# A change to a kernel

A Trainium2 kernel in raw Bass. Each change is traced through the code before it is run; then its result is given, and at the end why.

## The inputs

From the reference program:

~~~python
kernel_name = 'mk_seq_preln_d1_jaxref_r8_c4ad2c'
~~~

The reference program's inputs, by name, type and shape:

~~~text
L0_attn_x: float32 [8, 512, 128]
L0_attn_Wq: float32 [128, 16, 64]
L0_attn_bq: float32 [16, 64]
L0_attn_Wk: float32 [128, 16, 64]
L0_attn_bk: float32 [16, 64]
L0_attn_Wv: float32 [128, 16, 64]
L0_attn_bv: float32 [16, 64]
L0_attn_Wo: float32 [16, 64, 128]
L0_attn_bo: float32 [128]
L0_attn_gamma: float32 [128]
L0_attn_beta: float32 [128]
L0_ffn_router_w: float32 [64, 128]
L0_ffn_e_bias: float32 [64]
L0_ffn_Wg: float32 [64, 128, 64]
L0_ffn_Wu: float32 [64, 128, 64]
L0_ffn_Wd: float32 [64, 64, 128]
L0_ffn_SWg: float32 [128, 128]
L0_ffn_SWu: float32 [128, 128]
L0_ffn_SWd: float32 [128, 128]
~~~

## The kernel

This version passes the check below. Parts that the changes do not touch are left out, as marked.

~~~python
from contextlib import ExitStack
import concourse.bass as bass
from concourse import mybir
P = 128
F32 = mybir.dt.float32
F16 = mybir.dt.float16
BF16 = mybir.dt.bfloat16
ALU = mybir.AluOpType
ACT = mybir.ActivationFunctionType
AX = mybir.AxisListType
B, S, D = 8, 512, 128
H, K = 16, 64
HP = H // 2
PAIRS = B * HP
QT = S // P
TOK = B * S
NT = TOK // P
E, G, TOPG, TOPK = 64, 8, 4, 8
EG = E // G
EP = E // 2
EXPERT = 64
TILES = EP + 1
ROUTE_SCALE = 2.5
LN_EPS, POST_EPS = 1e-5, 1e-3
ROW_SCALE = 1024.0
EXP_SHIFT = 5.0
Q1, Q2, K1, K2 = range(4)
ZQH, ZQL, ZKH, ZKL = range(4)
UNROLL = HP
ST_BANK = (0, 1, 2, 0, 1, 2, 0, 1)
ST_FREE = (-1, 0, -2, 1, 2, 3, 4, 5)
FIRST, LOOP_END = 12, 52
ROUTE_0 = 56
DVE_0 = {0: (1,), 1: (2,), 2: (3,), 9: (7,), 10: (8,), 15: (12,), 21: (16,), 22: (17,), 23: (18, 19), 24: (20, 21),
         25: (22, 23), 26: (24,), 27: (25,), 28: (26,), 29: (27,), 30: (28,)}
POOL_0 = {0: (1,), 2: (2,), 3: (3,), 7: (6,), 10: (8,), 20: (14,)}
ACT_0 = {5: (4,), 6: (5,), 12: (9,), 13: (10,), 15: (11,), 19: (14,), 31: (30,)}
PE_0 = {15: (8,), 19: (11,), 31: (27,)}
DVE_N = {1: (1,), 2: (2,), 3: (3,), 8: (7,), 9: (8,), 15: (12,), 19: (16,), 20: (17,), 21: (18, 19), 22: (20, 21),
         23: (22, 23), 24: (24,), 25: (25,), 26: (26,), 27: (27,), 28: (28,)}
POOL_N = {3: (3,), 5: (2,), 6: (6,), 9: (8,), 17: (14,)}
ACT_N = {5: (4,), 6: (5,), 11: (9,), 12: (10,), 14: (11,), 17: (14,), 30: (30,)}
PE_N = {11: (8,), 14: (11,), 27: (27,)}
PE_TAIL_UP = {2: ((64, 0),), 3: ((64, 1),), 4: ((64, 2), (64, 3))}
PE_TAIL = {2: ((65, 0),), 5: ((65, 3),)}
ACT_TAIL = {2: ((64, 0),), 5: ((65, 0),)}
DVE_TAIL = {2: ((64, 1),), 3: ((64, 3),), 4: ((65, 0),), 6: ((65, 1),), 9: ((66, 0),)}
def layer(nc, x, Wq, bq, Wk, bk, Wv, bv, Wo, bo, gamma, beta, router_w, e_bias,
          Wg, Wu, Wd, SWg, SWu, SWd, out):
    with ExitStack() as ctx:
        def sem(name):
            return ctx.enter_context(nc.semaphore(name))
        ARENA = 53200
        arena = ctx.enter_context(nc.sbuf_tensor("arena", [P, ARENA], F32))
        top = [0]
        def take(words, at=None):
            if at is None:
                at = top[0]
                top[0] += words
                assert top[0] <= ARENA, top[0]
            return arena[:, at:at + words]
        def f16(ap):
            return ap.bitcast(F16)
# ... lines 64 to 95 left out
        rden = take(2 * QT).rearrange("p (r t) -> p r t", r=2)
        w_raw = take(2 * 3 * P).rearrange("p (r k n) -> p r k n", r=2, k=3)
        raw_q, raw_k = (take(H * K, num_at + i * H * K) for i in range(2))
        raw_v, raw_o = (take(H * K, num_at + i * H * K) for i in (4, 5))
        bv_rows = take(HP * P, num_at + 6 * H * K).rearrange("p (n c) -> p n c", n=HP)
        router_raw = take(D, num_at + 7 * H * K)
        bo_b = take(D, num_at + 7 * H * K + D)
        row_scale = take(S, num_at + 7 * H * K + 2 * D)
        stat = take(8 * NT).rearrange("p (k t) -> p k t", k=8)
        half_pow_a = take(NT)
        def tiles4(ap):
            return ap.rearrange("p (t d) -> p t d", t=QT)
        dead = (B - 1) * S // 2
        top[0] = xT_hi_at
        xin, x2 = [tiles4(take(S))], [tiles4(take(S))]
        ya = tiles4(take(S))
        bn, mean_var = tiles4(take(QT * 6)), tiles4(take(QT * 2))
        veps, rstd, total, share, nmean, shift = (take(QT) for _ in range(6))
        tri = take(G * G)
        assert top[0] <= xT_hi_at + dead
        top[0] = xT_lo_at
        xf = tiles4(take(S))
        fT_hi, fT_lo = ([f16(take(S // 2))] for _ in range(2))
        coef_rows = [take(S)[0:E, :]]
        scores = tiles4(take(QT * E))
        assert top[0] <= xT_lo_at + dead
        top[0] = wqkv_at
        work1, work2, work3, work4 = (take(QT * E) for _ in range(4))
        sfc = tiles4(take(QT * E))
        assert top[0] <= wqkv_at + 4 * (H * K // 2)
        top[0] = stack_at
        coef_b = take(4 * S).rearrange("p (r q) -> p r q", r=4)
        xin.append(tiles4(take(S)))
        x2.append(tiles4(take(S)))
        for ring in (fT_hi, fT_lo):
            ring.append(f16(take(S // 2)))
        top[0] = stack_at + 2 * 2 * 4 * S // 2
# ... lines 133 to 138 left out
        coef_hbm = [nc.dram_tensor(f"coef_rows{i}", (E, S), F32, kind="Internal").ap() for i in range(2)]
        bank = [ctx.enter_context(nc.psum_tensor(f"bank{i}", [P, 1024], F32)) for i in range(4)]
# ... lines 141 to 180 left out
        maxrow = sem("maxrow")
        scores_t = sem("scores_t")
        exp_done = sem("exp_done")
        lo_pool = sem("lo_pool")
# ... lines 185 to 195 left out
        rstd_done = sem("rstd_done")
        scaled = sem("scaled")
        gained = sem("gained")
        x2_done = sem("x2_done")
        c_var = sem("c_var")
        xf_done = sem("xf_done")
        tr_c = sem("tr_c")
        tr_c_hi = sem("tr_c_hi")
        tr_c_lo = sem("tr_c_lo")
        logits = sem("logits")
        sigm = sem("sigm")
        coef = sem("coef")
        sfc_done = sem("sfc_done")
        coef_t = sem("coef_t")
        coef_sb = sem("coef_sb")
        route_step = sem("route_step")
        coef_out = sem("coef_out")
        coef_in = [sem(f"coef_in{i}") for i in range(4)]
        tri_done = sem("tri_done")
        g_ps = sem("g_ps")
        u_ps = sem("u_ps")
        silu_done = sem("silu_done")
        prod_done = sem("prod_done")
        hid_done = sem("hid_done")
        hid_hi_done = sem("hid_hi_done")
        hid_lo_done = sem("hid_lo_done")
        down_done = sem("down_done")
        y_copied = sem("y_copied")
        y_back = sem("y_back")
        out_ready = sem("out_ready")
        out_sent = sem("out_sent")
        def bank_c(m):
            return ps_proj if isinstance(m, int) and m == 0 else ps_turn
        def max_bank(pair, q):
            return (bank[2], bank[0], bank[1], bank[2])[q] if isinstance(pair, int) and pair == 0 else bank[2]
        def proj_bank(t, which):
            return ps8[1] if isinstance(t, int) and (t, which) == (0, 1) else ps_proj
        def block_0_at(parts, p, s):
            return parts.get((p - ROUTE_0) * 4 + s, ()) if isinstance(p, int) and p < PAIRS else ()
        def tail(run, pieces):
            for p, s in pieces:
                run(p, p % HP, p // HP, (s,))
        def wait(eng, s, value):
            if isinstance(value, int) and value <= 0:
                return
            eng.wait_ge(s, value)
        def upto(value, most):
            return min(value, most) if isinstance(value, int) else value
        def valid(pair, off=0):
            return not isinstance(pair, int) or 0 <= pair + off < PAIRS
        def steps(run, eng):
            for p in range(-3, FIRST):
                run(p, p % UNROLL, p // HP)
            with eng.Fori(0, (LOOP_END - FIRST) // UNROLL) as i:
                for u in range(UNROLL):
                    run(i * UNROLL + (FIRST + u), (FIRST + u) % UNROLL, i + (FIRST + u) // HP)
            for p in range(LOOP_END, PAIRS):
                run(p, p % UNROLL, p // HP)
        def batch_of(u, batch, off):
            return (u + off) % HP, batch + (u + off) // HP
        def blocks(eng, run):
            run(0, 0, False)
            with eng.Fori(0, B // 2 - 1) as i:
                run(i * 2 + 1, 1, False)
                run(i * 2 + 2, 0, False)
            run(B - 1, 1, True)
        block = ctx.enter_context(nc.Block())
        @block.sync
        def _(sp):
            xv = x.rearrange("b (t p) d -> p (b t) d", p=P)
            def vector(dst, src, done):
                with nc.allow_non_contiguous_dma(reason="small vectors"):
                    sp.dma_start(dst, src.rearrange("h k -> (h k)").rearrange("(n p) -> p n", p=P)).then_inc(done, 16)
# ... lines 269 to 274 left out
            def load_rest():
                sp.dma_start(raw_v, Wv.rearrange("d h k -> d (h k)")).then_inc(in_vo, 16)
                sp.dma_start(raw_o.rearrange("p (n c) -> p n c", n=HP),
                             Wo.rearrange("h k d -> (h k) d").rearrange("(n p) d -> p n d", p=P)).then_inc(in_vo, 16)
                vector(bv_c, bv, in_rest)
                for dst, src in ((gamma_b, gamma), (beta_b, beta), (bo_b, bo), (ebias_b, e_bias)):
                    sp.dma_start(dst, src.partition_broadcast(P)).then_inc(in_rest, 16)
                sp.dma_start(router_raw[0:E, :], router_w).then_inc(in_rest, 16)
                for n, src in enumerate((SWg, SWu, SWd)):
                    sp.dma_start(w_raw[:, 0, n, :], src).then_inc(w_in[0], 16)
            xb = x.rearrange("b (t p) d -> b p t d", p=P)
            ov = out.rearrange("b (t p) d -> b p t d", p=P)
            def rows(n):
                return slice(n, n + 1) if isinstance(n, int) else bass.ds(n, 1)
            def load_x(m, r):
                sp.dma_start(xin[r], xb[rows(m)].rearrange("o p t d -> p (o t) d")).then_inc(x_in[r], 16)
            def run(p, u, batch):
                t = p + 3
                if valid(t):
                    wait(sp, scores_t, 8 * p)
                    if isinstance(p, int) and p == ROUTE_0:
                        load_x(0, 0)
                    r, z, odd = (u + 3) % 4, (u + 3) % 2, (u + 3) % 2
                    sp.wait_ge(qk_lo, 2 * t + 2)
                    for h in range(2):
                        a = flat[h * K:(h + 1) * K, z, :, :]
                        high, low = stack[0:K, r, h, :, :], stack[K:P, r, h, :, :]
                        sp.dma_start(high[:, Q1:Q2 + 1, :], a[:, ZQH:ZQH + 1, :].broadcast_to([K, 2, S])).then_inc(stacked[odd], 16)
                        sp.dma_start(high[:, K1:K2 + 1, :], a[:, ZKH:ZKL + 1, :]).then_inc(stacked[odd], 16)
                        sp.dma_start(low[:, Q1:K1 + 1:2, :], a[:, ZQL:ZKH + 1, :]).then_inc(stacked[odd], 16)
                if isinstance(p, int) and p == -3:
                    load_rest()
                w = p + 2
                if u % 2 == 0 and (not isinstance(w, int) or 0 <= w < PAIRS):
                    v, vb = batch_of(u, batch, 2)
                    tile, r = vb * (HP // 2) + v // 2 + 1, (v // 2 + 1) % 2
# ... lines 311 to 318 left out
            def send(n, r):
                sp.wait_ge(out_ready, n + 1)
                sp.dma_start(ov[rows(n)].rearrange("o p t d -> p (o t) d"), x2[r]).then_inc(out_sent, 16)
            def run_block(n, r, last):
                later = not isinstance(n, int) or n > 0
                sp.wait_ge(coef_sb, n + 1)
                sp.dma_start(coef_hbm[r], coef_rows[r]).then_inc(coef_out, 16)
                if not later:
                    sp.wait_ge(scores_t, 8 * (PAIRS - 2))
                sp.wait_ge(coef_out, n * 16 + 16)
                for k in range(1, TILES):
# ... lines 330 to 333 left out
                    for h in range(2):
                        sp.dma_start(coef_b[h * EXPERT:(h + 1) * EXPERT, (k - 1) % 4, :],
                                     coef_hbm[r][2 * k - 2 + h:2 * k - 1 + h, :].broadcast_to([EXPERT, S])
                                     ).then_inc(coef_in[(k - 1) % 4], 16)
                    if k == 2 and not last:
                        load_x(n + 1, 1 - r)
                    if k == 8 and later:
# ... lines 341 to 345 left out
        def _(pool):
            pool.memset(ident, 0.0).then_inc(pool_const, 1)
            pool.wait_ge(pool_const, 1)
            pool.affine_select(out=ident, in_=ident, compare_op=ALU.not_equal, fill=1.0, base=0,
                               pattern=[[-1, P]], channel_multiplier=1).then_inc(pool_const, 1)
            pool.memset(row_scale, ROW_SCALE).then_inc(pool_const, 1)
            pool.memset(v_hi[:, :, :, :, K:K + 1], 1.0).then_inc(pool_const, 1)
            pool.memset(half_pow, -0.5).then_inc(pool_const, 1)
            pool.memset(half_pow_a, -0.5).then_inc(pool_const, 1)
            pool.wait_ge(pool_const, 6)
            pool.memset(negmax, 0.0).then_inc(negmax_zero, 1)
            def deviations(tiles, counted):
                pool.wait_ge(dve_step, counted)
                pool.tensor_tensor(stat[:, 1, tiles], stat[:, 6, tiles], half_pow_a[:, tiles], ALU.pow).then_inc(a_rstd, 1)
            deviations(slice(0, QT), A_VAR0)
            pool.wait_ge(in_rest, 6 * 16)
            for n in range(HP):
                pool.tensor_copy(bv_rows[:, n, :], bv_c[:, n:n + 1].broadcast_to([P, P])).then_inc(bv_spread, 1)
            deviations(slice(QT, NT), A_VAR1)
            def route(m, r, k):
                if k == 1 and isinstance(m, int) and m == 0:
                    pool.wait_ge(scores_t, 8 * ROUTE_0)
                    pool.memset(tri, 1.0).then_inc(tri_done, 1)
                    pool.wait_ge(tri_done, 1)
                    pool.affine_select(out=tri.rearrange("p (g h) -> p g h", g=G), in_=tri.rearrange("p (g h) -> p g h", g=G),
                                       compare_op=ALU.is_gt, fill=0.0, base=0, pattern=[[1, G], [-1, G]],
                                       channel_multiplier=0).then_inc(tri_done, 1)
                if k in (3, 8):
                    pool.wait_ge(c_var, m * 2 + (1 if k == 3 else 2))
                    pool.tensor_tensor(rstd, veps, half_pow, ALU.pow).then_inc(rstd_pow, 1)
                    pool.wait_ge(rstd_pow, m * 2 + (1 if k == 3 else 2))
                    pool.tensor_tensor(shift, nmean, rstd, ALU.mult).then_inc(rstd_done, 1)
                if k == 6:
                    pool.wait_ge(scaled, m + 1)
                    pool.tensor_tensor(ya, ya, gamma_b.unsqueeze(1).broadcast_to([P, QT, D]), ALU.mult).then_inc(gained, 1)
                    wait(pool, out_sent, (m - 1) * 16)
                    pool.wait_ge(xbeta, m + 1)
                    pool.wait_ge(gained, m + 1)
                    pool.tensor_tensor(x2[r], ya, xin[r], ALU.add).then_inc(x2_done, 1)
                if k == 14:
                    pool.wait_ge(sigm, m + 1)
                    if isinstance(m, int) and m == 0:
                        pool.wait_ge(qk_proj, 2 * PAIRS)
                    pool.tensor_tensor(sfc, scores, ebias_b.unsqueeze(1).broadcast_to([P, QT, E]),
                                       ALU.add).then_inc(sfc_done, 1)
                if k == 2:
                    count = m // 2 + 1 if isinstance(m, int) else block_i[0] + 2
                    pool.wait_ge(x_in[r], count * 16)
                    pool.tensor_tensor(xin[r], xin[r],
                                       beta_b.unsqueeze(1).broadcast_to([P, QT, D]), ALU.add).then_inc(xbeta, 1)
            def run(p, u, batch):
                def lo(s):
                    for h in range(2):
                        pool.wait_ge(exp_done, 8 * p + 2 * s + h + 1)
                        if s == 0 and h == 0:
                            wait(pool, ctx_ps, 2 * (p - 2) + 2)
                        for q in (slice(0, S // 2), slice(S // 2, S)):
                            last = pool.tensor_tensor(num_lo[:, u % 2, s, h, q], num[:, u % 2, s, h, q],
                                                      num_hi[:, u % 2, s, h, q, 1], ALU.subtract)
                    last.then_inc(lo_pool, 1)
# ... lines 406 to 419 left out
                for s in range(4):
                    if valid(p):
                        lo(s)
                    for k in block_0_at(POOL_0, p, s):
                        route(0, 0, k)
                if not isinstance(p, int) or -2 <= p - u % 2 < PAIRS:
                    split_weights()
            steps(run, pool)
            def tile(t, r):
                pool.wait_ge(hid_hi_done, t + 1)
                wait(pool, down_done, t - 5)
                for q in range(2):
                    at = slice(q * S // 2, (q + 1) * S // 2)
                    last = pool.tensor_tensor(hid_lo[:, r, at], hid[:, r, at], hid_hi[:, r, at], ALU.subtract)
                last.then_inc(hid_lo_done, 1)
            block_i = [None]
            def run_block(n, r, last):
                for k in range(1, TILES if last else TILES + 1):
                    if not last:
                        for part in POOL_N.get(k, ()):
                            route(n + 1, 1 - r, part)
                    tile(n * TILES + k, (r * TILES + k) % 6)
# ... lines 442 to 449 left out
        def _(act):
            n_act = [0]
            def step(ins):
                ins.then_inc(act_step, 1)
                n_act[0] += 1
# ... lines 455 to 464 left out
            def hi_block(n):
                act.wait_ge(tr_a, n + 1)
                nc.scalar.activation(xT_hi[:, n * S:(n + 1) * S], ps_proj if n else ps8[0], ACT.Copy).then_inc(tr_a_hi, 1)
# ... lines 468 to 489 left out
            def route(m, r, k):
                if k in (4, 5):
                    act.wait_ge(rstd_done, m * 2 + 1)
                    for t in ((0, 1) if k == 4 else (2, 3)):
                        last = nc.scalar.activation(ya[:, t, :], ya[:, t, :], ACT.Identity,
                                                    bias=shift[:, t:t + 1], scale=rstd[:, t:t + 1])
                    if k == 5:
                        last.then_inc(scaled, 1)
                if k in (9, 10):
                    act.wait_ge(rstd_done, m * 2 + 2)
                    for t in ((0, 1) if k == 9 else (2, 3)):
                        last = nc.scalar.activation(xf[:, t, :], x2[r][:, t, :], ACT.Identity,
                                                    bias=shift[:, t:t + 1], scale=rstd[:, t:t + 1])
                    if k == 10:
                        last.then_inc(xf_done, 1)
                if k == 11:
                    act.wait_ge(tr_c, m + 1)
                    nc.scalar.activation(fT_hi[r], bank_c(m), ACT.Copy).then_inc(tr_c_hi, 1)
                if k == 14:
                    act.wait_ge(logits, m + 1)
                    nc.scalar.activation(scores, bank_c(m)[:, 0:QT * E].rearrange("p (t e) -> p t e", t=QT), ACT.Sigmoid).then_inc(sigm, 1)
                if k == 30:
                    act.wait_ge(coef_t, m + 1)
                    wait(act, coef_out, (m - 1) * 16)
                    nc.scalar.activation(coef_rows[r], bank_c(m)[0:E, :], ACT.Copy).then_inc(coef_sb, 1)
            def run(p, u, batch, slots=range(4)):
                t = p + 3
                def hi(which, n):
                    act.wait_ge(qk_proj, 2 * t + which + 1)
                    if which == 0 and (not isinstance(t, int) or t >= 2):
                        act.wait_ge(max_scores, 4 * (t - 2) + 1)
                    bias = (bq8, bk_c)[which]
                    nc.scalar.activation(flat[:, (u + 3) % 2, (ZQH, ZKH)[which], :], proj_bank(t, which), ACT.Identity,
                                         bias=bias[:, n:n + 1]).then_inc(qk_hi, 1)
                for s in slots:
                    if valid(p):
                        if isinstance(p, int) and p == 1 and s == 0:
                            act.wait_ge(dve_step, A_DONE)
                        for h in range(2):
                            if s == 0 and h == 0:
                                wait(act, ctx_ps, 2 * (p - 2) + 2)
                            act.wait_ge(scores_t, 8 * p + 2 * s + h + 1)
                            nc.scalar.activation(num[:, u % 2, s, h, :], ps_st[ST_BANK[2 * s + h]],
                                                 ACT.Exp).then_inc(exp_done, 1)
# ... lines 534 to 564 left out
            def silu(t, r):
                act.wait_ge(g_ps, t + 1)
                nc.scalar.activation(ps_gate[r % 3], ps_gate[r % 3], ACT.Silu).then_inc(silu_done, 1)
            def hid_hi_tile(t, r):
                act.wait_ge(hid_done, t + 1)
                wait(act, down_done, t - 5)
                nc.scalar.activation(hid_hi[:, r, :], hid[:, r, :], ACT.Copy).then_inc(hid_hi_done, 1)
            def take_sum(n):
                act.wait_ge(down_done, (n + 1) * TILES)
                nc.scalar.activation(ysb, ps_down, ACT.Copy).then_inc(y_copied, 1)
            def run_block(n, r, last):
                for k in range(1, TILES if last else TILES + 1):
# ... lines 577 to 582 left out
                    if not last:
                        for part in ACT_N.get(k, ()):
                            route(n + 1, 1 - r, part)
                if last:
# ... lines 587 to 591 left out
        def _(dve):
            n_step = [0]
            def step(ins):
                ins.then_inc(dve_step, 1)
                n_step[0] += 1
                dve.wait_ge(dve_step, n_step[0])
            def step_no_wait(ins):
                ins.then_inc(dve_step, 1)
                n_step[0] += 1
            stats_a = take(NT * 6, numlo_at).rearrange("p (t k) -> p t k", k=6)
            def statistics(t0, t1):
                for t in range(t0, t1):
                    step_no_wait(nc.vector.bn_stats(stats_a[:, t, :], xn[:, t, :]))
            def variance(t0, t1, expected):
                dve.wait_ge(dve_step, n_step[0])
                m0, m1, c0, c1 = (stats_a[:, t0:t1, i] for i in (1, 4, 2, 5))
                st = stat[:, :, t0:t1]
                step_no_wait(nc.vector.tensor_tensor(st[:, 2, :], m0, m1, ALU.add))
                step_no_wait(nc.vector.tensor_tensor(st[:, 3, :], m0, m1, ALU.subtract))
                step(nc.vector.tensor_tensor(st[:, 4, :], c0, c1, ALU.add))
                step_no_wait(nc.vector.tensor_scalar(st[:, 0, :], st[:, 2, :], 0.5, None, ALU.mult))
                step(nc.vector.scalar_tensor_tensor(out=st[:, 5, :], in0=st[:, 3, :], scalar=0.25,
                                                    in1=st[:, 3, :], op0=ALU.mult, op1=ALU.mult))
                step(nc.vector.scalar_tensor_tensor(out=st[:, 2, :], in0=st[:, 4, :], scalar=1.0 / D,
                                                    in1=st[:, 5, :], op0=ALU.mult, op1=ALU.add))
                step(nc.vector.tensor_scalar(st[:, 6, :], st[:, 2, :], LN_EPS, None, ALU.add))
                assert n_step[0] == expected, (n_step[0], expected)
            dve.wait_ge(in_x0, 16)
# ... lines 620 to 622 left out
            for t in range(QT):
                step_no_wait(nc.vector.tensor_scalar(xn[:, t, :], xn[:, t, :], stat[:, 0, t:t + 1],
                                                     stat[:, 1, t:t + 1], ALU.subtract, ALU.mult))
            assert n_step[0] == XN_READY, n_step[0]
            dve.wait_ge(in_qk, 4 * 16)
            step_no_wait(nc.vector.tensor_scalar(bq8, bq8, K ** -0.5, None, ALU.mult))
            def weights_lo(dst, hi_, raw, scale=1.0):
                step_no_wait(nc.vector.scalar_tensor_tensor(
                    out=dst, in0=raw.rearrange("p (n c) -> p n c", n=HP), scalar=scale, in1=hi_,
                    op0=ALU.mult, op1=ALU.subtract))
            def lo_block(n):
                dve.wait_ge(tr_a_hi, n + 1)
                nc.vector.tensor_tensor(xT_lo[:, n * S:(n + 1) * S], ps_proj if n else ps8[0], xT_hi[:, n * S:(n + 1) * S],
                                        ALU.subtract).then_inc(tr_a_lo, 1)
# ... lines 637 to 643 left out
            def rest_of_a(p, s):
# ... lines 645 to 659 left out
                if (p, s) == (0, 2):
                    dve.wait_ge(bias_done, 1)
                    step_no_wait(nc.vector.tensor_tensor(attn_bias, ps8[3][:, 0:D], bo_b, ALU.add))
                    assert n_step[0] == A_DONE, n_step[0]
                if (p, s) == (0, 3):
                    dve.wait_ge(a_rstd, 2)
                    nc.vector.scalar_tensor_tensor(out=stat[:, 7, QT:], in0=stat[:, 0, QT:], scalar=-1.0,
                                                   in1=stat[:, 1, QT:], op0=ALU.mult, op1=ALU.mult).then_inc(a_shift, 1)
                if (p, s) in TURN_AT:
                    lo_block(TURN_AT[p, s])
            def route(m, r, k):
                counted = [ROUTE_AT.get(k, 0)]
                def own(ins):
                    ins.then_inc(route_step, 1)
                    counted[0] += 1
                def settled():
                    dve.wait_ge(route_step, m * ROUTE_STEPS + counted[0])
                def then(ins):
                    own(ins)
                    settled()
                def all_tiles(row):
                    return row.unsqueeze(1).broadcast_to([P, QT, row.shape[1]])
                if k == 1:
                    if isinstance(m, int) and m == 0:
                        dve.wait_ge(scores_t, 8 * ROUTE_0)
                        dve.wait_ge(y_added, HP)
                    at = slice(m * QT, (m + 1) * QT) if isinstance(m, int) else bass.ds(m * QT, QT)
                    then(nc.vector.tensor_tensor(ya, xn[:, at, :], all_tiles(attn_bias), ALU.add))
                if k in (2, 7):
                    if k == 7:
                        dve.wait_ge(x2_done, m + 1)
                    for t in range(QT):
                        own(nc.vector.bn_stats(bn[:, t, :], (ya if k == 2 else x2[r])[:, t, :]))
                    settled()
                if k in (3, 8):
                    for t in range(QT):
                        own(nc.vector.bn_aggr(mean_var[:, t, :], bn[:, t, :]))
                    settled()
                    then(nc.vector.tensor_scalar(nmean, mean_var[:, :, 0], -1.0, None, ALU.mult))
                    eps = POST_EPS if k == 3 else LN_EPS
                    nc.vector.tensor_scalar(veps, mean_var[:, :, 1], eps, None, ALU.add).then_inc(c_var, 1)
                if k == 12:
                    dve.wait_ge(tr_c_hi, m + 1)
# ... lines 703 to 705 left out
                hi4, lo4 = (work1[:, i * n4:(i + 1) * n4].rearrange("p (n e) -> p n e", e=4) for i in range(2))
                hi2, mid2, lo2, sec2 = (work2[:, i * n2:(i + 1) * n2].rearrange("p (n e) -> p n e", e=2) for i in range(4))
                hi1, mid1, lo1, sec1, gsum, rank = (work1[:, i * n1:(i + 1) * n1] for i in range(6))
                if k == 16:
                    dve.wait_ge(sfc_done, m + 1)
                    own(nc.vector.tensor_tensor(hi4, g8[:, :, 0:4], g8[:, :, 4:8], ALU.max))
                    own(nc.vector.tensor_tensor(lo4, g8[:, :, 0:4], g8[:, :, 4:8], ALU.min))
                if k == 17:
                    settled()
                    own(nc.vector.tensor_tensor(hi2, hi4[:, :, 0:2], hi4[:, :, 2:4], ALU.max))
                    own(nc.vector.tensor_tensor(mid2, hi4[:, :, 0:2], hi4[:, :, 2:4], ALU.min))
                    then(nc.vector.tensor_tensor(lo2, lo4[:, :, 0:2], lo4[:, :, 2:4], ALU.max))
                    own(nc.vector.tensor_tensor(sec2, mid2, lo2, ALU.max))
                if k == 18:
                    settled()
                    own(nc.vector.tensor_tensor(hi1, hi2[:, :, 0], hi2[:, :, 1], ALU.max))
                    own(nc.vector.tensor_tensor(mid1, hi2[:, :, 0], hi2[:, :, 1], ALU.min))
                    own(nc.vector.tensor_tensor(lo1, sec2[:, :, 0], sec2[:, :, 1], ALU.max))
                if k == 19:
                    settled()
                    then(nc.vector.tensor_tensor(sec1, mid1, lo1, ALU.max))
                    own(nc.vector.tensor_tensor(gsum, hi1, sec1, ALU.add))
                mine = gsum.rearrange("p (t g) -> p t g", t=QT).unsqueeze(3).broadcast_to([P, QT, G, G])
                other = gsum.rearrange("p (t g) -> p t g", t=QT).unsqueeze(2).broadcast_to([P, QT, G, G])
                pairs3, pairs4 = (w.rearrange("p (t g h) -> p t g h", t=QT, g=G) for w in (work3, work4))
                taken, masked = (w.rearrange("p (t e) -> p t e", t=QT) for w in (work3, work4))
                if k == 20:
                    settled()
                    own(nc.vector.tensor_tensor(pairs4, other, mine, ALU.is_gt))
                    own(nc.vector.tensor_tensor(pairs3, other, mine, ALU.is_ge))
                if k == 21:
                    settled()
                    if isinstance(m, int) and m == 0:
                        dve.wait_ge(tri_done, 2)
                    then(nc.vector.tensor_tensor(taken, taken, all_tiles(tri), ALU.mult))
                    own(nc.vector.tensor_tensor(work3, work3, work4, ALU.max))
                if k == 22:
                    settled()
                    then(nc.vector.tensor_reduce(rank, work3.rearrange("p (n h) -> p n h", h=G), AX.X, ALU.add))
                    own(nc.vector.tensor_scalar(rank, rank, float(TOPG) - 0.5, None, ALU.is_lt))
                if k == 23:
                    settled()
                    then(nc.vector.tensor_tensor(work4.rearrange("p (n e) -> p n e", e=EG), g8,
                                                 rank.unsqueeze(2).broadcast_to([P, QT * G, EG]), ALU.mult))
                best = work2[:, 0:QT * TOPK].rearrange("p (t k) -> p t k", t=QT)
                if k == 24:
                    for t in range(QT):
                        own(nc.vector.max(best[:, t, :], masked[:, t, :]))
                    settled()
                if k == 25:
                    for t in range(QT):
                        own(nc.vector.match_replace(taken[:, t, :], best[:, t, :], masked[:, t, :], -3.0e38))
                    settled()
                if k == 26:
                    then(nc.vector.tensor_scalar(work3, work3, -2.0e38, None, ALU.is_lt))
                    own(nc.vector.tensor_tensor(sfc, scores, taken, ALU.mult))
                if k == 27:
                    settled()
                    then(nc.vector.tensor_reduce(total, sfc, AX.X, ALU.add))
                    then(nc.vector.tensor_scalar(total, total, 1e-20, 1 / ROUTE_SCALE, ALU.add, ALU.mult))
                    own(nc.vector.reciprocal(share, total))
                if k == 28:
                    settled()
                    nc.vector.tensor_tensor(sfc, sfc, share.unsqueeze(2).broadcast_to([P, QT, E]), ALU.mult).then_inc(coef, 1)
                assert counted[0] == ROUTE_AT.get(k, 0) + ROUTE_COUNT.get(k, 0), k
            def run(p, u, batch, slots=range(4)):
                t = p + 3
                def row_max(s):
                    pair, q, up = p + 1 + (s + 2) // 4, (s + 2) % 4, u + 1 + (s + 2) // 4
                    if not valid(pair):
                        return
                    if q == 0:
                        wait(dve, negmax_done, pair - 1)
                    dve.wait_ge(max_scores, 4 * pair + q + 1)
                    nc.vector.tensor_reduce(rmax[:, up % 2, q, :], max_bank(pair, q).rearrange("p (h k) -> p h k", h=2),
                                            AX.X, ALU.max).then_inc(max_done, 1)
                for s in slots:
                    if s == 0 and valid(p, -3):
                        _, b = batch_of(u, batch, -3)
                        dve.wait_ge(y_ps, p - 3 + 1)
                        wait(dve, y_added, p - 3)
                        dst = xn[:, bass.ds(b * QT, QT), :] if not isinstance(b, int) else xn[:, b * QT:b * QT + QT, :]
                        nc.vector.tensor_tensor(dst, ps_turn.rearrange("p (t d) -> p t d", t=QT), dst,
                                                ALU.add).then_inc(y_added, 1)
                    if s % 2 == 1 and valid(p, -1):
                        h, o = s // 2, (u + 1) % 2
# ... lines 792 to 797 left out
                        nc.vector.tensor_tensor(ctxn[:, o, :, h * K:(h + 1) * K], c[:, :, 0:K],
                                                rden[:, h, :].unsqueeze(2).broadcast_to([P, QT, K]),
                                                ALU.mult).then_inc(ctx_done, 1)
                    row_max(s)
                    if s == 1 and valid(p, -2):
# ... lines 803 to 805 left out
                    if s < 2 and valid(t):
                        n = batch_of(u, batch, 3)[0]
                        dve.wait_ge(qk_hi, 2 * t + s + 1)
                        nc.vector.scalar_tensor_tensor(out=flat[:, (u + 3) % 2, (ZQL, ZKL)[s], :], in0=proj_bank(t, s),
                                                       scalar=(bq8, bk_c)[s][:, n:n + 1],
                                                       in1=flat[:, (u + 3) % 2, (ZQH, ZKH)[s], :],
                                                       op0=ALU.add, op1=ALU.subtract).then_inc(qk_lo, 1)
                    if s == 2 and valid(p):
                        dve.wait_ge(v_hi_done, p + 1)
# ... lines 815 to 817 left out
                    if isinstance(p, int) and p < FIRST:
                        rest_of_a(p, s)
                    for k in block_0_at(DVE_0, p, s):
                        route(0, 0, k)
            steps(run, dve)
            def tile(n, r, k):
# ... lines 824 to 827 left out
                if k > 0:
                    j = k - 1
                    dve.wait_ge(coef_in[j % 4], n * (EP // 4 * 32) + (j // 4 + 1) * 32)
                    nc.vector.tensor_tensor(prod[:, i % 2, :], coef_b[:, j % 4, :], ps_up[i % 3],
                                            ALU.mult).then_inc(prod_done, 1)
                else:
                    nc.vector.tensor_copy(prod[:, i % 2, :], ps_up[i % 3]).then_inc(prod_done, 1)
# ... lines 835 to 837 left out
                nc.vector.tensor_tensor(hid[:, i % 6, :], prod[:, i % 2, :], ps_gate[i % 3],
                                        ALU.mult).then_inc(hid_done, 1)
            def add_sum(n, r):
                dve.wait_ge(y_back, n + 1)
                nc.vector.tensor_tensor(x2[r], ps8[7].rearrange("p (t d) -> p t d", t=QT), x2[r],
                                        ALU.add).then_inc(out_ready, 1)
            def run_block(n, r, last):
                for k in range(1, TILES if last else TILES + 1):
                    tile(n, r, k)
                    if isinstance(n, int) and n == 0:
                        tail(run, DVE_TAIL.get(k, ()))
                        if k == max(DVE_TAIL):
                            dve.wait_ge(y_added, PAIRS)
                    if k == 3 and (not isinstance(n, int) or n > 0):
                        add_sum(n - 1, 1 - r)
                    if not last:
                        for part in DVE_N.get(k, ()):
                            route(n + 1, 1 - r, part)
            tail(run, ((PAIRS, 0),))
# ... lines 857 to 860 left out
        def _(pe):
            def mm(out_, lhsT, rhs, start, stop):
                return nc.tensor.matmul(out_, lhsT, rhs, start=start, stop=stop, skip_group_check=True)
            def product(out_, a_hi, a_lo, b_hi, b_lo, start=True, stop=True):
                mm(out_, a_hi, b_hi, start, False)
                mm(out_, a_hi, b_lo, False, False)
                return mm(out_, a_lo, b_hi, False, stop)
            def transposes(n):
                wait(pe, a_norm, n)
                for t in range(QT):
                    last = nc.tensor.transpose((ps_proj if n else ps8[0])[:, t * P:(t + 1) * P], xn[:, n * QT + t, :], ident)
                last.then_inc(tr_a, 1)
# ... lines 873 to 890 left out
            def tokens(pair, off=0, n=S):
                at = pair // HP * S + off
                return xT_hi[:, at:at + n], xT_lo[:, at:at + n]
            def route(m, r, k):
                if k == 8:
                    pe.wait_ge(xf_done, m + 1)
                    if isinstance(m, int) and m == 0:
                        pe.wait_ge(v_lo_done, ROUTE_0 + 4)
                    if isinstance(m, int) and m == 1:
                        pe.wait_ge(y_added, PAIRS)
                    for t in range(QT):
                        last = nc.tensor.transpose(bank_c(m)[:, t * P:(t + 1) * P], xf[:, t, :], ident)
                    last.then_inc(tr_c, 1)
                if k == 11:
                    pe.wait_ge(tr_c_lo, m + 1)
                    if isinstance(m, int) and m == 0:
                        pe.wait_ge(v_lo_done, ROUTE_0 + 5)
                    for t in range(QT):
                        ts_ = slice(t * P, (t + 1) * P)
                        last = product(bank_c(m)[:, t * E:(t + 1) * E], fT_hi[r][:, ts_], fT_lo[r][:, ts_], router_hi, router_lo)
                    last.then_inc(logits, 1)
                if k == 27:
                    if isinstance(m, int) and m == 0:
                        pe.wait_ge(coef, 1)
                        pe.wait_ge(v_lo_done, PAIRS)
                    for t in range(QT):
                        last = nc.tensor.transpose(bank_c(m)[0:E, t * P:(t + 1) * P], sfc[:, t, :], ident)
                    last.then_inc(coef_t, 1)
            def gate_up(n, r, k):
                if k >= TILES:
                    n, r, k = n + 1, 1 - r, k - TILES
                t, i = n * TILES + k, r * TILES + k
                if isinstance(n, int) and n == 0 and k == TILES - 1:
                    pe.wait_ge(w_split, TILES)
                wait(pe, hid_done, t - 2)
                product(ps_gate[i % 3], w_hi[:, k, 0, :], w_lo[:, k, 0, :], fT_hi[r], fT_lo[r]).then_inc(g_ps, 1)
                wait(pe, prod_done, t - 2)
                product(ps_up[i % 3], w_hi[:, k, 1, :], w_lo[:, k, 1, :], fT_hi[r], fT_lo[r]).then_inc(u_ps, 1)
            def run(p, u, batch, slots=range(4)):
                t = p + 3
                def query_tile(s):
                    pair, q, up = p + 1 + (s + 2) // 4, (s + 2) % 4, u + 1 + (s + 2) // 4
                    if not valid(pair):
                        return
                    if q == 0:
                        half = (p + 2) // 2 if isinstance(p, int) else batch * (HP // 2) + (u + 2) // 2
                        pe.wait_ge(stacked[up % 2], 96 * (half + 1))
                    wait(pe, max_done, 4 * pair + q if pair > 0 else q - 2)
                    for h in range(2):
                        st = stack[:, up % 4, h, :, :]
                        last = mm(max_bank(pair, q)[:, h * S:(h + 1) * S], st[:, Q1, q * P:(q + 1) * P], st[:, K1, :], True, True)
                    last.then_inc(max_scores, 1)
                for s in slots:
                    if valid(p):
# ... lines 945 to 947 left out
                        for h in range(2):
# ... lines 949 to 952 left out
                            mm(o, st[:, K1, ks], st[:, Q1, :], True, False)
                            mm(o, st[0:K + 2, K2, ks], st[0:K + 2, Q2, :], False, True).then_inc(scores_t, 1)
                    if valid(p, -1):
                        h, q0, o = s // 2, 2 * (s % 2), (u + 1) % 2
# ... lines 957 to 980 left out
                    if s < 2 and valid(t):
                        n, _ = batch_of(u, batch, 3)
                        wh, wl = ((wq_hi, wq_lo), (wk_hi, wk_lo))[s]
                        if s == 0:
                            wait(pe, v_lo_done, p)
                            if not valid(p, -1):
                                wait(pe, qk_lo, 2 * t)
                            if (p - 1, 3) in TURN_AT:
                                pe.wait_ge(tr_a_lo, TURN_AT[p - 1, 3] + 1)
                            if p == ROUTE_0 + 4:
                                pe.wait_ge(tr_c_lo, 1)
                        elif t == 0:
# ... lines 993 to 996 left out
                    if s == 2 and valid(p):
# ... lines 998 to 1000 left out
                        pe.wait_ge(qk_lo, upto(2 * t + 2, 2 * PAIRS))
                        if p == ROUTE_0 + 5:
                            pe.wait_ge(sigm, 1)
                        for k in range(QT):
# ... lines 1005 to 1028 left out
            def down(n, r, k):
                if k == TILES:
                    n, r, k = n + 1, 1 - r, 0
                t, i = n * TILES + k, r * TILES + k
                pe.wait_ge(hid_lo_done, t + 1)
                if k == 0:
                    wait(pe, y_copied, n)
                product(ps_down, w_hi[:, k, 2, :], w_lo[:, k, 2, :], hid_hi[:, i % 6, :], hid_lo[:, i % 6, :],
                        start=k == 0, stop=k == TILES - 1).then_inc(down_done, 1)
            def transpose_sum(n, last):
                pe.wait_ge(y_copied, n + 1)
                if not last:
                    pe.wait_ge(coef_sb, n + 2)
                for k in range(QT):
                    last = nc.tensor.transpose(ps8[7][:, k * P:(k + 1) * P], ysb[:, k * P:(k + 1) * P], ident)
                last.then_inc(y_back, 1)
            def run_block(n, r, last):
                for k in range(1, TILES if last else TILES + 1):
                    if not (last and k + 4 >= TILES):
                        gate_up(n, r, k + 4)
                    if k == 27 and not last:
                        pe.wait_ge(coef, n + 2)
                    down(n, r, k)
                    if isinstance(n, int) and n == 0:
                        tail(run, PE_TAIL.get(k, ()))
                    if not last:
                        for part in PE_N.get(k, ()):
                            route(n + 1, 1 - r, part)
                transpose_sum(n, last)
            pe.wait_ge(w_split, TILES - 1)
            pe.wait_ge(exp_done, 8 * PAIRS)
            for k in range(5):
                if k == 1:
                    pe.wait_ge(coef_sb, 1)
                gate_up(0, 0, k)
                tail(run, PE_TAIL_UP.get(k, ()))
            pe.wait_ge(ctx_done, 2 * PAIRS)
            down(0, 0, 0)
            blocks(pe, run_block)
A_VAR0 = QT + 7
XN_READY = A_VAR0 + QT
Q_READY = XN_READY + 2
QK_READY = XN_READY + 3
A_VAR1 = QK_READY + NT - QT + 7
V_READY = A_VAR1 + 1
ROUTER_READY = A_VAR1 + 3
A_DONE = A_VAR1 + 4
ACT_QK = 1 + 8 + 2
ACT_VO = ACT_QK + 2
ACT_REST = ACT_QK + 3
STATS_AT = {(-3, 1): (QT, 12), (-3, 2): (12, 16), (-3, 3): (16, 20), (-2, 0): (20, 26), (-2, 1): (26, NT)}
TURN_AT = {(n + n // 2 + 1, 3): n for n in range(1, B)}
NORM_AT = {(n + n // 2, 3): (n, range(QT)) for n in range(1, B)}
ROUTE_COUNT = {1: 1, 2: QT, 3: QT + 1, 7: QT, 8: QT + 1, 16: 2, 17: 4, 18: 3, 19: 2,
               20: 2, 21: 2, 22: 2, 23: 1, 24: QT, 25: QT, 26: 2, 27: 3, 28: 0}
ROUTE_AT = {k: sum(c for j, c in ROUTE_COUNT.items() if j < k) for k in ROUTE_COUNT}
ROUTE_STEPS = sum(ROUTE_COUNT.values())
_INS = ["x", "Wq", "bq", "Wk", "bk", "Wv", "bv", "Wo", "bo", "gamma", "beta"]
_FFN = ["router_w", "e_bias", "Wg", "Wu", "Wd", "SWg", "SWu", "SWd"]
def kernel(**inputs):
    import numpy as np
    import concourse.bacc as bacc
    from concourse.bass_utils import run_bass_kernel_spmd
    nc = bacc.Bacc("TRN2", target_bir_lowering=False, num_devices=1)
    arrays, args = {}, []
    for name in ["L0_attn_" + n for n in _INS] + ["L0_ffn_" + n for n in _FFN]:
        a = np.ascontiguousarray(inputs[name])
        arrays[f"in_{name}"] = a
        args.append(nc.dram_tensor(f"in_{name}", a.shape, mybir.dt.from_np(a.dtype), kind="ExternalInput").ap())
    out = nc.dram_tensor("out_0", (B, S, D), F32, kind="ExternalOutput").ap()
    layer(nc, *args, out)
    result = run_bass_kernel_spmd(nc, [arrays], core_ids=[0])
    return result.results[0]["out_0"]
~~~

## The check

Each version is built for the chip and then run in the instruction-level simulator with its race detector on. The run must end, and the outputs must be finite and agree with the reference within bounds. A version can fail by a data race, a semaphore race, a deadlock, NaN or inf, wrong values, a read of memory that it has not written, or a refusal by the build. The simulator fills memory that was never written with NaN and refuses most reads of bytes that still belong to an earlier tile.

## Change 1, to the kernel above

~~~diff
--- before.py
+++ after.py
@@ -31,16 +31,16 @@
 ST_FREE = (-1, 0, -2, 1, 2, 3, 4, 5)
 FIRST, LOOP_END = 12, 52
 ROUTE_0 = 56
-DVE_0 = {0: (1,), 1: (2,), 2: (3,), 9: (7,), 10: (8,), 15: (12,), 21: (16,), 22: (17,), 23: (18, 19), 24: (20, 21),
-         25: (22, 23), 26: (24,), 27: (25,), 28: (26,), 29: (27,), 30: (28,)}
-POOL_0 = {0: (1,), 2: (2,), 3: (3,), 7: (6,), 10: (8,), 20: (14,)}
+DVE_0 = {0: (1,), 1: (2,), 2: (3,), 9: (7,), 10: (8,), 15: (12,), 21: (16,), 22: (17,), 23: (18, 19), 24: (20,),
+         25: (21, 23), 26: (24,), 27: (25,), 28: (26,), 29: (27,), 30: (28,)}
+POOL_0 = {2: (2,), 3: (3,), 7: (6,), 10: (8,), 20: (14,)}
 ACT_0 = {5: (4,), 6: (5,), 12: (9,), 13: (10,), 15: (11,), 19: (14,), 31: (30,)}
 PE_0 = {15: (8,), 19: (11,), 31: (27,)}
-DVE_N = {1: (1,), 2: (2,), 3: (3,), 8: (7,), 9: (8,), 15: (12,), 19: (16,), 20: (17,), 21: (18, 19), 22: (20, 21),
-         23: (22, 23), 24: (24,), 25: (25,), 26: (26,), 27: (27,), 28: (28,)}
-POOL_N = {3: (3,), 5: (2,), 6: (6,), 9: (8,), 17: (14,)}
-ACT_N = {5: (4,), 6: (5,), 11: (9,), 12: (10,), 14: (11,), 17: (14,), 30: (30,)}
-PE_N = {11: (8,), 14: (11,), 27: (27,)}
+DVE_N = {1: (1,), 2: (2,), 3: (3,), 9: (7,), 10: (8,), 15: (12,), 18: (16,), 19: (17,), 20: (18, 19), 21: (20,),
+         22: (21,), 23: (23, 24), 24: (25,), 25: (26,), 26: (27,), 27: (28,)}
+POOL_N = {3: (3,), 4: (2,), 6: (5,), 7: (6,), 10: (8,), 17: (14,)}
+ACT_N = {5: (4,), 6: (5,), 12: (9,), 13: (10,), 15: (11,), 17: (14,), 29: (30,)}
+PE_N = {10: (8,), 12: (11,), 24: (27,)}
 PE_TAIL_UP = {2: ((64, 0),), 3: ((64, 1),), 4: ((64, 2), (64, 3))}
 PE_TAIL = {2: ((65, 0),), 5: ((65, 3),)}
 ACT_TAIL = {2: ((64, 0),), 5: ((65, 0),)}
@@ -111,7 +111,6 @@
         ya = tiles4(take(S))
         bn, mean_var = tiles4(take(QT * 6)), tiles4(take(QT * 2))
         veps, rstd, total, share, nmean, shift = (take(QT) for _ in range(6))
-        tri = take(G * G)
         assert top[0] <= xT_hi_at + dead
         top[0] = xT_lo_at
         xf = tiles4(take(S))
@@ -211,7 +210,6 @@
         route_step = sem("route_step")
         coef_out = sem("coef_out")
         coef_in = [sem(f"coef_in{i}") for i in range(4)]
-        tri_done = sem("tri_done")
         g_ps = sem("g_ps")
         u_ps = sem("u_ps")
         silu_done = sem("silu_done")
@@ -363,21 +361,15 @@
                 pool.tensor_copy(bv_rows[:, n, :], bv_c[:, n:n + 1].broadcast_to([P, P])).then_inc(bv_spread, 1)
             deviations(slice(QT, NT), A_VAR1)
             def route(m, r, k):
-                if k == 1 and isinstance(m, int) and m == 0:
-                    pool.wait_ge(scores_t, 8 * ROUTE_0)
-                    pool.memset(tri, 1.0).then_inc(tri_done, 1)
-                    pool.wait_ge(tri_done, 1)
-                    pool.affine_select(out=tri.rearrange("p (g h) -> p g h", g=G), in_=tri.rearrange("p (g h) -> p g h", g=G),
-                                       compare_op=ALU.is_gt, fill=0.0, base=0, pattern=[[1, G], [-1, G]],
-                                       channel_multiplier=0).then_inc(tri_done, 1)
                 if k in (3, 8):
                     pool.wait_ge(c_var, m * 2 + (1 if k == 3 else 2))
                     pool.tensor_tensor(rstd, veps, half_pow, ALU.pow).then_inc(rstd_pow, 1)
                     pool.wait_ge(rstd_pow, m * 2 + (1 if k == 3 else 2))
                     pool.tensor_tensor(shift, nmean, rstd, ALU.mult).then_inc(rstd_done, 1)
-                if k == 6:
+                if k == 5:
                     pool.wait_ge(scaled, m + 1)
                     pool.tensor_tensor(ya, ya, gamma_b.unsqueeze(1).broadcast_to([P, QT, D]), ALU.mult).then_inc(gained, 1)
+                if k == 6:
                     wait(pool, out_sent, (m - 1) * 16)
                     pool.wait_ge(xbeta, m + 1)
                     pool.wait_ge(gained, m + 1)
@@ -725,24 +717,21 @@
                     settled()
                     then(nc.vector.tensor_tensor(sec1, mid1, lo1, ALU.max))
                     own(nc.vector.tensor_tensor(gsum, hi1, sec1, ALU.add))
-                mine = gsum.rearrange("p (t g) -> p t g", t=QT).unsqueeze(3).broadcast_to([P, QT, G, G])
-                other = gsum.rearrange("p (t g) -> p t g", t=QT).unsqueeze(2).broadcast_to([P, QT, G, G])
-                pairs3, pairs4 = (w.rearrange("p (t g h) -> p t g h", t=QT, g=G) for w in (work3, work4))
                 taken, masked = (w.rearrange("p (t e) -> p t e", t=QT) for w in (work3, work4))
+                groups, left = (w.rearrange("p (t g) -> p t g", t=QT) for w in (gsum, rank))
+                first = work2[:, 0:QT * G].rearrange("p (t g) -> p t g", t=QT)
                 if k == 20:
                     settled()
-                    own(nc.vector.tensor_tensor(pairs4, other, mine, ALU.is_gt))
-                    own(nc.vector.tensor_tensor(pairs3, other, mine, ALU.is_ge))
+                    for t in range(QT):
+                        own(nc.vector.max(first[:, t, :], groups[:, t, :]))
+                    settled()
+                    own(nc.vector.memset(first[:, :, TOPG:], 3.0e38))
                 if k == 21:
                     settled()
-                    if isinstance(m, int) and m == 0:
-                        dve.wait_ge(tri_done, 2)
-                    then(nc.vector.tensor_tensor(taken, taken, all_tiles(tri), ALU.mult))
-                    own(nc.vector.tensor_tensor(work3, work3, work4, ALU.max))
-                if k == 22:
-                    settled()
-                    then(nc.vector.tensor_reduce(rank, work3.rearrange("p (n h) -> p n h", h=G), AX.X, ALU.add))
-                    own(nc.vector.tensor_scalar(rank, rank, float(TOPG) - 0.5, None, ALU.is_lt))
+                    for t in range(QT):
+                        own(nc.vector.match_replace(left[:, t, :], first[:, t, :], groups[:, t, :], -3.0e38))
+                    settled()
+                    own(nc.vector.tensor_scalar(rank, rank, -2.0e38, None, ALU.is_lt))
                 if k == 23:
                     settled()
                     then(nc.vector.tensor_tensor(work4.rearrange("p (n e) -> p n e", e=EG), g8,
@@ -910,8 +899,8 @@
                         last = product(bank_c(m)[:, t * E:(t + 1) * E], fT_hi[r][:, ts_], fT_lo[r][:, ts_], router_hi, router_lo)
                     last.then_inc(logits, 1)
                 if k == 27:
+                    pe.wait_ge(coef, m + 1)
                     if isinstance(m, int) and m == 0:
-                        pe.wait_ge(coef, 1)
                         pe.wait_ge(v_lo_done, PAIRS)
                     for t in range(QT):
                         last = nc.tensor.transpose(bank_c(m)[0:E, t * P:(t + 1) * P], sfc[:, t, :], ident)
@@ -1046,8 +1035,6 @@
                 for k in range(1, TILES if last else TILES + 1):
                     if not (last and k + 4 >= TILES):
                         gate_up(n, r, k + 4)
-                    if k == 27 and not last:
-                        pe.wait_ge(coef, n + 2)
                     down(n, r, k)
                     if isinstance(n, int) and n == 0:
                         tail(run, PE_TAIL.get(k, ()))
@@ -1080,7 +1067,7 @@
 TURN_AT = {(n + n // 2 + 1, 3): n for n in range(1, B)}
 NORM_AT = {(n + n // 2, 3): (n, range(QT)) for n in range(1, B)}
 ROUTE_COUNT = {1: 1, 2: QT, 3: QT + 1, 7: QT, 8: QT + 1, 16: 2, 17: 4, 18: 3, 19: 2,
-               20: 2, 21: 2, 22: 2, 23: 1, 24: QT, 25: QT, 26: 2, 27: 3, 28: 0}
+               20: QT + 1, 21: QT + 1, 23: 1, 24: QT, 25: QT, 26: 2, 27: 3, 28: 0}
 ROUTE_AT = {k: sum(c for j, c in ROUTE_COUNT.items() if j < k) for k in ROUTE_COUNT}
 ROUTE_STEPS = sum(ROUTE_COUNT.values())
 _INS = ["x", "Wq", "bq", "Wk", "bk", "Wv", "bv", "Wo", "bo", "gamma", "beta"]
~~~

### Trace

1. The diff, in order.
- Schedule tables: `DVE_0` becomes 24: (20,), 25: (21, 23). `POOL_0` loses `0: (1,)` and keeps `7: (6,)`. `DVE_N`, `POOL_N`, `ACT_N` and `PE_N` shift; `POOL_N` now has `6: (5,), 7: (6,)`.
- `tri` (64 words) and the semaphore `tri_done` go.
- Pool `route`: the k == 1 body goes, with its wait on `scores_t` and its wait on `tri_done`. The old k == 6 body is cut in two: k == 5 waits `scaled`, multiplies `ya` and increments `gained`; k == 6 waits `out_sent`, `xbeta` and `gained`, and writes `x2[r]`.
- DVE `route`: pairwise ranking in `work3`/`work4` becomes max plus match_replace over `gsum`, `rank` and `first` (in `work2`). k == 22 goes.
- PE `route`: k == 27 waits `coef` at m + 1 for every m; the wait `coef >= n + 2` in `run_block` goes.
- `ROUTE_COUNT` for 20 and 21 becomes QT + 1, and 22 goes.

2. Do the new counts hold? k = 20 owns 4 max operations and one memset, 5 = QT + 1. k = 21 owns 4 match_replace and one tensor_scalar, 5. No table names 22 any more, so `ROUTE_AT` has no gap. The per-layer total goes from 50 to 54, and `settled` uses `m * ROUTE_STEPS`, which follows. The assert on `counted[0]` holds.

3. Is the new ranking sound? With QT = 4, G = 8 and n1 = 32, taken from the use of `work1` as six blocks (the lines that set n1 are left out), `gsum` and `rank` are blocks 4 and 5 of `work1`, 128 to 159 and 160 to 191. `first` is words 0 to 31 of `work2`, where `hi2` lies; `hi2` was last read in k = 18, and k = 19 and k = 20 both settle. The four max operations write each row's 8 sorted sums, `settled()` closes them, and the memset replaces entries 4 to 7 by 3.0e38, which match no sum. k = 21 settles first, and match_replace marks the four best with -3.0e38 in `rank`. After another `settled()`, `is_lt` against -2.0e38 gives 1.0 for chosen groups and 0.0 otherwise. That is the mask that k = 23 multiplies into `work4`. Every element of `rank` is written before that read.

4. `best` uses the same 32 words of `work2` as `first`. Could k = 24 overwrite values still being read? k = 21 settles its match_replace before the tensor_scalar, and k = 23 settles and ends in `then`. So in `23: (23, 24)` the max operations also see a completed `work4`.

5. The waits lost with pool k == 1. `scores_t >= 8 * ROUTE_0` preceded the write of `tri` in the dead part of `xT_hi`. Later pool accesses there keep other orderings: k = 2 waits `x_in`, whose load follows SP's `wait(sp, scores_t, 8 * p)` at p = ROUTE_0; k = 3 waits `c_var`, and DVE had waited `scores_t` in its k == 1. The only printed reader of `tri` was the removed multiply, with its `tri_done` wait.

6. Now the split of k == 6, for block 0. Printed pool calls are `for k in block_0_at(POOL_0, p, s): route(0, 0, k)` in `run` and `route(n + 1, 1 - r, part)` in `run_block`. In the first, `block_0_at` looks up (p - 56) * 4 + s. By hand:
- index 2, p = 56, s = 2: `route(0, 0, 2)`, increments `xbeta` to 1.
- index 3, p = 56, s = 3: `route(0, 0, 3)`, increments `rstd_done` to 1.
- index 7, p = 57, s = 3: `route(0, 0, 6)`.
- index 10, p = 58, s = 2: `route(0, 0, 8)`; index 20: `route(0, 0, 14)`.
No entry holds 5. Does some other entry of the old 6 still do the multiply? The k == 6 body now starts at `wait(pool, out_sent, (m - 1) * 16)`, so it does not.

7. What does `route(0, 0, 6)` then meet? `wait(pool, out_sent, -16)` returns at once. `pool.wait_ge(xbeta, 1)` is met by index 2. `pool.wait_ge(gained, 1)` needs an increment of `gained`. The only printed one is `.then_inc(gained, 1)` in k == 5. The other printed path to k == 5 is `POOL_N[6]`, with m = n + 1 at least 1, in `run_block`, which follows `steps(run, pool)` on the same queue. The Pool engine takes its queue in order, so an instruction behind a blocked wait cannot release it. The left out lines 406 to 419 fall inside the pool `run` around `split_weights`; nothing printed shows an increment there, and every other `gained` line is in `route`.

8. What does the stall hold up? Pool stops at p = 57, s = 3, so `x2_done` stays 0. DVE reaches index 9 (p = 58, s = 1), `route(0, 0, 7)`, with `dve.wait_ge(x2_done, m + 1)`, and stops. `lo_pool` increments for later pairs never come. None of these can raise `gained`, so the wait is never met on any schedule. ACT k = 4 and 5 (indexes 5 and 6) do run and raise `scaled`, but for block 0 nobody waits on it.

9. For m >= 1, do the shifted tables add a cycle? `POOL_N` 6: (5,) waits `scaled` from ACT at 6, and 7: (6,) follows it; DVE 9: (7,) waits `x2_done`. PE at 10 waits `xf_done` from ACT at 13; PE has issued `gate_up` to tile 14 by then. PE at 24 waits `coef` from DVE at 27, with `gate_up` issued to tile 28. The printed tile waits allow this distance; lines 577 to 582, 824 to 827 and 835 to 837 are left out, so ACT's and DVE's exact lead is open. These trips come after step 7 and are never reached.

10. Weighing. The new ranking, its counts and its buffer reuse hold. The fault is that the multiply moved to part 5, `POOL_N` gained an entry for it, and `POOL_0` did not. Even without the wait, block 0 would miss its gamma, but the wait on `gained` comes first and stops the pool queue for good. No earlier race or refusal follows from the printed lines. The forecast is that the run hangs at `pool.wait_ge(gained, m + 1)` with m = 0.

Verdict before the run: it deadlocks (chance of passing: 3 in 100).

### Result

The version deadlocked.

~~~text
DeadlockException: Deadlock detected!
simulate(): machine quiescent with 16 timeline(s) still parked — deadlock:
  Core 0: PL waits for an instruction of its own.
  The program has branches, so an instruction said to be still to come may never run.
  Core 0: PL is stuck at I-2132 (TensorTensor, kernel.py:376): gained (Sem152) is 0 and must be >= 1. PL I-2336 (TensorTensor, kernel.py:371) would add 1, but come
~~~

## Trying a fix

Steps 6, 7 and 10 of the trace found this fault. The message matches them: PL I-2132 is the wait on `gained` (0, must be >= 1) ahead of the k == 6 add, and I-2336 is the k == 5 multiply from `POOL_N`, further on in the same queue; the message is cut there. Part 5 must join `POOL_0` before part 6.

~~~diff
--- before.py
+++ after.py
@@ -34,5 +34,5 @@
 DVE_0 = {0: (1,), 1: (2,), 2: (3,), 9: (7,), 10: (8,), 15: (12,), 21: (16,), 22: (17,), 23: (18, 19), 24: (20,),
          25: (21, 23), 26: (24,), 27: (25,), 28: (26,), 29: (27,), 30: (28,)}
-POOL_0 = {2: (2,), 3: (3,), 7: (6,), 10: (8,), 20: (14,)}
+POOL_0 = {2: (2,), 3: (3,), 7: (5, 6), 10: (8,), 20: (14,)}
 ACT_0 = {5: (4,), 6: (5,), 12: (9,), 13: (10,), 15: (11,), 19: (14,), 31: (30,)}
 PE_0 = {15: (8,), 19: (11,), 31: (27,)}
~~~

At index 7 the Pool engine now waits for `scaled`, which ACT raises at index 6, multiplies `ya`, raises `gained` to 1 and goes on to `x2[r]`, in the order of the old k == 6 body. No count or space changes. The remaining risk is a fault that the hang hid: PE now waits at 10 and 12 for ACT at 13 and 15, and ACT's lead over its tiles is in left-out lines. The printed waits allow it, so a pass is likely. Chance of passing: 87 in 100.

The patched version passed the check.

The run confirms that the patched version ends within the bounds; it was not run on a chip. The patch cures the fault and keeps the split, giving up nothing of the change. The first try calls I-2132 "the wait on `gained`"; the message calls it a TensorTensor at line 376, the add which that wait holds. The forecast's remaining doubt, ACT's lead, rested on left-out lines; this run finished with it. At 12 the PE's own wait is on `tr_c_lo`, whose increment is in no printed line; that ACT's part at 15 stands behind it is inferred from DVE's wait on `tr_c_hi`. `POOL_N` already holds part 5 ahead of part 6, so no other printed place needs mending.

## Why change 1 failed

The deciding rule comes from the code and the message: a wait that still needs an increment which stands behind it on its own in-order queue cannot be met. A chip would hang too. The Trainium skill (PSUM page) calls the GpSimd queue strict FIFO, and its hang page lists unsatisfiable waits as a cause.

In the kernel before the change, the multiply and the wait shared one body under k == 6, so an entry 6 ran both.

The trace in hindsight. The forecast before the first run, a deadlock, was right, by the real cause. Steps 6 and 7 decided it, by listing the entries of `POOL_0` and finding no part 5 among them.

One small slip, in step 7: "every other `gained` line is in `route`"; the declaration `gained = sem("gained")` stands in `layer`, though it increments nothing.

Step 5 is also wrong to call the removed multiply the only printed reader of `tri`: the Pool's `affine_select` read it too, through `in_=`. That instruction went with the k == 1 body, so the step's conclusion stands.

Step 7 also has the pool's `run_block` follow `steps(run, pool)`; the call sits in left out lines. The deadlock message bears that order out, since it places the increment still to come on the Pool queue. The message also gives `gained` as 0 at the stall, so lines 406 to 419 had not raised it by then.

The total of 54 route steps recounts correctly, but step 2 calls it per-layer: `m * ROUTE_STEPS` makes it the count for one block, and the layer runs eight. Step 9 left ACT's and DVE's lead open; the patched version keeps those tables and ran to its end, so they close no cycle in the simulator.

To carry over. When a step of a table-driven schedule is split in two and the second half waits on the first in the same in-order queue, check every table that names the old step, the one for the first block included, for an entry of the new half ahead of the wait.
